# A change to a kernel

A Trainium2 kernel in raw Bass. Each change is traced through the code before it is run; then its result is given, and at the end why.

## The inputs

The reference program's inputs, by name, type and shape:

~~~text
x: float32 [4, 256, 256]
itok_BxS_13_99985: int32 [4, 256]
ctx_2048: float32 [4, 256, 256]
L0_attn_W_in: float32 [1344, 256]
L0_attn_conv_w: float32 [768, 4]
L0_attn_dt_bias: float32 [64]
L0_attn_A_log: float32 [64]
L0_attn_D: float32 [64]
L0_attn_norm_w: float32 [512]
L0_attn_W_out: float32 [256, 512]
L0_ffn_conv_w: float32 [256, 2]
L0_ffn_Wq: float32 [256, 128]
L0_ffn_Wk: float32 [256, 128]
L0_ffn_Wv: float32 [256, 256]
L0_ffn_Wg: float32 [256, 256]
L0_ffn_router_w: float32 [16, 16, 2]
L0_ffn_Wout: float32 [256, 256]
~~~

## The kernel

This version passes the check below. Parts that the changes do not touch are left out, as marked.

~~~python
from contextlib import ExitStack
import concourse.bass as bass
from concourse import mybir
ALU = mybir.AluOpType
ACT = mybir.ActivationFunctionType
F32 = mybir.dt.float32
I32 = mybir.dt.int32
BF16 = mybir.dt.bfloat16
AX_X = mybir.AxisListType.X
P = 128
B, L, D = 4, 256, 256
C = L // P
KD = D // P
HID, H, PH, N = 512, 64, 8, 128
MZ = HID // P
MX = (HID + 2 * N) // P
WIN = HID + MX * P + P
E = 4
VOCAB = 12500
EPS = 1e-5
QH, QK, QV = 16, 8, 16
DK, DV = 128, 256
PAIR_AT = [sum(B - d for d in range(lag)) for lag in range(B)]
NPAIR = sum(B - d for d in range(B))
LEVELS = [(128, 32), (32, 8), (8, 2), (2, 1)]
NL = len(LEVELS)
QUARTER = P // 4
SRC = [(lv, i) for lv in range(NL - 1) for i in range(1, 4)]
NS = len(SRC)
SEAM = NS + NL
NSLOT = SEAM + 1
EARLY = 8
BY_POOL = 4
USES = [NL, NL + 1]
NU = sum(USES)
SUMMED = [n - NL + 1 for n in USES]
NTERM = NU + C
# ... lines 38 to 64 left out
def decoder_layer(nc, t, out):
    ctx = ExitStack()
    with ctx:
        def sb(name, shape, dt=F32):
            return ctx.enter_context(nc.sbuf_tensor(name, shape, dt))
        def sem(name):
            return ctx.enter_context(nc.semaphore(name))
        PS = ctx.enter_context(nc.psum_tensor("PS", [P, 8, 512], F32))
# ... lines 73 to 78 left out
        a_log = sb("a_log", [P, 1])
        sign = sb("sign", [P, 1])
        ident = sb("ident_sb", [P, P])
        decay_m = sb("decay_m", [P, NSLOT + 1, P])
        cb_m = sb("cb_m", [P, NL, P])
        ctxw = sb("ctxw", [P, E, KD, D])
        w3 = sb("w3", [P, KD, 2 * DK + 2 * DV])
        conv3_w = sb("conv3_w", [P, KD, 2])
        rw = sb("rw", [P, QH, QV, 2])
        w_route = sb("w_route", [P, KD, QH])
        w_out3 = sb("w_out3", [P, KD, D])
        rot = sb("rot_sb", [P, C * B, 2, QK])
        mask = sb("mask", [P, E, B * L], BF16)
        st = sb("st", [P, B * C, 6])
        mv = sb("mv", [P, B * C, 2])
        ve = sb("ve", [P, B * C])
# ... lines 95 to 103 left out
        ARENA = 28100
        arena = sb("arena", [P, ARENA])
        def places(region, at, *shapes):
            views = []
            for shape in shapes:
                size = 1
                for n in shape:
                    size *= n
                assert at + size <= region.shape[1]
                v = region[:, at:at + size]
                names = "abcde"[:len(shape)]
                if len(shape) > 1:
                    v = v.rearrange(f"p ({' '.join(names)}) -> p {' '.join(names)}",
                                    **dict(zip(names[1:], shape[1:])))
                views.append(v)
                at += size
            return views
# ... lines 121 to 123 left out
        CHUNKS = B * NSLOT * C * H + C * NS * HID
        cbm, junk, xsd, srcx, coefd, yzT, sq, cbd, ms, rms, term = places(
            arena, CHUNKS, (C, NL + 1, P), (C, P), (C, HID), (HID,), (C, H), (C, MZ, P), (C, MZ, P),
            (C,), (C,), (C,), (NTERM, HID))
        h_sb, ids_f, ge_f, w_in = places(arena, CHUNKS, (2, C, D), (B * L,), (3, B * L // 2), (KD, WIN))
        ids = ids_f.bitcast(I32)
        ge = ge_f.bitcast(BF16)
        (h2, hm, st2, mv2, ve2, rs2, st3, mv3, ve3, rs3, q_all, k_all, v_all, g_all, delta, rwd, h3, sg, p,
         h3_prev, cacc, xc3, qk, ra, rb, wv_part, wv_mean, prod, pv, wl, eq, ind, th, cnt, sc, var, rsh, dev, osq) = places(
            arena, 0, (2, D), (E, KD, L), (2, 6), (2, 2), (2,), (2,), (2, 6), (2, 2), (2,), (2,),
            (C * B, DK), (C * B, DK), (C * B, DV), (C * B, DV), (C * B, QH), (DV,), (2, D), (KD, L), (KD, L),
            (C * 3, KD, P), (2, KD, P), (2, KD, P), (2, 2 * DK), (2, 2 * DK), (2, 2 * DK), (KD, DV), (KD, QH),
            (C, NPAIR * DK), (C, NPAIR * DV), (C, NPAIR * QH), (C, NPAIR * QH), (C, B * QH), (C, B * QH),
            (C, B * QH), (C, B * QH), (C, B * QH), (C, B * QH), (C, B * QH), (C, B * DV))
        assert 2 * D + E * KD * L + 64 <= 2 * NSLOT * C * H
        pm, ogT = places(zT_all.rearrange("p m t -> p (m t)"), 0, (E, KD, L), (C, B, KD, P))
        og, = places(xs_all.rearrange("p i n -> p (i n)"), 0, (C, B * DV))
        OUT_BANKS = ((2, 7), (3, 4))
        def after(b, per, k):
            return per * (b + 1) + k
        def before(b, per, k):
            return per * b + k
        sems = {}
        def counted(name, per):
            sems[name] = (sem(name), per)
            return sems[name][0]
        in_x = [sem(f"in_x{c}") for c in range(C)]
        in_ident, in_dt, in_w1, in_small, in_const, in_ids, in_late = (sem(n) for n in
            ("in_ident", "in_dt", "in_w1", "in_small", "in_const", "in_ids", "in_late"))
# ... lines 153 to 213 left out
        h3T_sb = counted("h3T_sb", 1)
        conv3 = counted("conv3", 2)
        xc3_ready = counted("xc3_ready", 1)
        pr_ps = counted("pr_ps", 2)
        pr_sb = counted("pr_sb", 3)
        rot_same = counted("rot_same", 1)
        rot_cross = counted("rot_cross", 1)
        rot_ready = counted("rot_ready", 2)
        dl_ready = counted("dl_ready", 1)
# ... lines 223 to 229 left out
        def prev_slot(j):
            return j + (j // 2 if isinstance(j, int) else 0)
        def by_rotated(ap):
            return ap.rearrange("p i (h d) -> p i h d", d=QK)
        def rotation(j, part, a, z):
            return rot[:, bass.ds(2 * j, 2), part, a:z].unsqueeze(2).broadcast_to([P, 2, 2 * QH, z - a])
        def two_positions(i):
            return slice(2 * i * DV, (2 * i + 2) * DV)
        def passes(eng, body):
            body(0, first=True, last=False)
            with eng.Fori(1, B - 1) as b:
                body(b, first=False, last=False)
            body(B - 1, first=False, last=True)
        def tok(ap, b):
            return ap[..., bass.ts(b, L)]
        def heads(ap):
            return ap.rearrange("p (h d) -> p h d", d=PH)
        def over_head(ap):
            return ap.unsqueeze(2).broadcast_to([P, H, PH])
        def levels_of(c):
            return [*range(NL)] if c == 0 else ["seam", *range(NL)]
        def by_block(ap, lv):
            par, blk = LEVELS[lv]
            return ap.rearrange("p (q i r) -> p i q r", i=4, r=blk)
        def product_bank(u):
            return 4 + (u % 2 if u > 1 else 1 - u)
        def terms(c):
            at = sum(USES[:c]) + c
            return [*range(at, at + USES[c] + 1)]
        block = ctx.enter_context(nc.Block())
        @block.sync
        def _(sp):
            for c in range(C):
                sp.dma_start(x_all[:, c * B:(c + 1) * B, :], t["x"][:, c * P:(c + 1) * P, :].rearrange("b p d -> p b d"))\
                    .then_inc(in_x[c], 16)
            sp.dma_start(ident[:, :], t["ident"]).then_inc(in_ident, 16)
            w_in_dram = t["w_in"].rearrange("(k p) n -> p k n", p=P)
            sp.dma_start(w_in[:, :, WIN - P:], w_in_dram[:, :, WIN - P:]).then_inc(in_dt, 16)
            sp.dma_start(dt_bias[:, :], t["dt_bias"]).then_inc(in_dt, 16)
            sp.dma_start(a_log[:, :], t["a_log"]).then_inc(in_dt, 16)
            sp.dma_start(sign[:, :], t["sign"]).then_inc(in_dt, 16)
            sp.dma_start(w_in[:, :, 0:WIN - P], w_in_dram[:, :, 0:WIN - P]).then_inc(in_w1, 16)
            sp.dma_start(conv_w[:, :, :], t["conv_w"].rearrange("(m p) k -> p m k", p=P)).then_inc(in_w1, 16)
            sp.dma_start(norm_w[:, :], t["norm_w"].rearrange("(m p) -> p m", p=P), allow_slow_non_contiguous=True).then_inc(in_small, 16)
            sp.dma_start(d_bc[:, :], t["d"].partition_broadcast(P)).then_inc(in_small, 16)
            sp.dma_start(w_out[:, :, :], t["w_out"].rearrange("(m p) n -> p m n", p=P)).then_inc(in_small, 16)
            sp.dma_start(decay_m[:, :, :], t["decay_masks"].rearrange("p (s j) -> p s j", j=P)).then_inc(in_const, 16)
            sp.dma_start(cb_m[:, :, :], t["cb_masks"].rearrange("p (s j) -> p s j", j=P)).then_inc(in_const, 16)
            for c in range(C):
                sp.dma_start(ids[:, c * B * P:(c + 1) * B * P].rearrange("p (b t) -> p b t", b=B),
                             t["ids"][:, c * P:(c + 1) * P].partition_broadcast(P)).then_inc(in_ids, 16)
            sp.dma_start(ctxw[:, :, :, :], t["ctxT"].rearrange("e (k p) n -> p e k n", p=P)).then_inc(in_late, 16)
            sp.dma_start(w3[:, :, :], t["w3"].rearrange("(k p) n -> p k n", p=P)).then_inc(in_late, 16)
            sp.dma_start(conv3_w[:, :, :], t["conv3_w"].rearrange("(k p) w -> p k w", p=P)).then_inc(in_late, 16)
            sp.dma_start(rw[:, :, :, :], t["router_w"].partition_broadcast(P)).then_inc(in_late, 16)
            sp.dma_start(w_out3[:, :, :], t["w_out3"].rearrange("(k p) n -> p k n", p=P)).then_inc(in_late, 16)
            sp.dma_start(rot[:, :, :, :], t["rot"].rearrange("p (i s d) -> p i s d", i=C * B, s=2)).then_inc(in_late, 16)
            for c in range(C):
                for i in range(2):
                    sp.wait_ge(out_ready, 2 * c + i + 1)
                    slots = slice(c * B + 2 * i, c * B + 2 * i + 2)
                    sp.dma_start(out[2 * i:2 * i + 2, c * P:(c + 1) * P, :].rearrange("b p d -> p b d"),
                                 x_all[:, slots, :]).then_inc(stored, 16)
            sp.wait_ge(stored, 16 * 2 * C)
        @block.tensor
        def _(pe):
# ... lines 296 to 316 left out
            def xbc_product(b):
                for q in range(MX // 2):
                    pe.wait_ge(taps, before(b, 18, 6 * q + 6))
                    for m in range(2):
                        for k in range(KD):
                            col = HID + (2 * q + m) * P
                            mm = pe.matmul(PS[:, 2 + q, m * L:(m + 1) * L], w_in[:, k, col:col + P],
                                           hT_all[:, k, bass.ts(b, L)], start=(k == 0), stop=(k == KD - 1))
                    mm.then_inc(xbc_ps, 1)
            def z_product(b):
                pe.wait_ge(z_sb, before(b, 1, 1))
                for m in range(MZ):
                    for k in range(KD):
                        mm = pe.matmul(PS[:, m // 2, (m % 2) * L:(m % 2 + 1) * L], w_in[:, k, m * P:(m + 1) * P],
                                       hT_all[:, k, bass.ts(b, L)], start=(k == 0), stop=(k == KD - 1))
                mm.then_inc(z_ps, 1)
# ... lines 333 to 359 left out
            def exponents(b):
                pe.wait_ge(ex_sb, before(b, 2, 2))
                EX = PS[:, 0:4, :].rearrange("p a (s c h) -> p (a s) c h", c=C, h=H)
# ... lines 363 to 405 left out
            def project(b, c):
                pe.wait_ge(yz_ready, after(b, C, c + 1))
                pe.wait_ge(x1_ready, after(b, C, c) if c else before(b, C, C))
                for m in range(MZ):
                    pe.matmul(PS[:, 7, 0:D], yzT[:, c, m, :], w_out[:, m, :], start=(m == 0), stop=(m == MZ - 1))
            def square_sum(b, c):
                pe.wait_ge(sq_ready, after(b, C, c + 1))
                for m in range(MZ):
                    mm = pe.matmul(PS[:, 7, D:D + 1], sq[:, c, m, :], ones[:, :], start=(m == 0), stop=(m == MZ - 1))
                mm.then_inc(o1_ps, 1)
            def expert_transpose(j):
                pe.wait_ge(hm_ready, before(j, 1, 1))
                pe.wait_ge(h2_ready, after(j, 1, 1))
                for c in range(C):
                    for k in range(KD):
                        mm = pe.transpose(PS[:, 0, k * L + c * P:k * L + (c + 1) * P],
                                          h2[:, c, k * P:(k + 1) * P], ident[:, :])
                mm.then_inc(h2T_ps, 1)
# ... lines 424 to 445 left out
            exponents(0)
            by_token(B - 1)
            pe.wait_ge(w_out_ready, 1)
            pe.wait_ge(taps, after(B - 1, 18, 18))
            pe.wait_ge(tok_sb, after(B - 1, 3, 3))
            passes(pe, chunks)
            pe.wait_ge(in_late, 96)
            def up(b, m):
                pe.wait_ge(hm_ready, after(b, 1, 1))
                pe.wait_ge(p_ready, before(b, 1, 1))
                for e in range(E):
                    for k in range(KD):
                        mm = pe.matmul(PS[:, 1, m * L:(m + 1) * L], ctxw[:, e, k, m * P:(m + 1) * P],
                                       hm[:, e, k, :], start=(e == 0 and k == 0), stop=(e == E - 1 and k == KD - 1))
                if m == KD - 1:
                    mm.then_inc(s_ps, 1)
            def down(b):
                pe.wait_ge(pm_ready, after(b, 1, 1))
                pe.wait_ge(pm_far_ready, after(b, 1, 1))
                pe.wait_ge(x2_ready, before(b, 1, 1))
                for c in range(C):
                    for e in range(E):
                        for k in range(KD):
                            mm = pe.matmul(PS[:, 2, c * D:(c + 1) * D], pm[:, e, k, c * P:(c + 1) * P],
                                           ctxw[:, e, k, :], start=(e == 0 and k == 0), stop=(e == E - 1 and k == KD - 1))
                mm.then_inc(y2_ps, 1)
            def retention_transpose(b):
                pe.wait_ge(h3T_sb, before(b, 1, 1))
                pe.wait_ge(h3_ready, after(b, 1, 1))
                for c in range(2):
                    for k in range(KD):
                        mm = pe.transpose(PS[:, 3, (c * KD + k) * P:(c * KD + k + 1) * P],
                                          h3[:, c, k * P:(k + 1) * P], ident[:, :])
                mm.then_inc(h3T_ps, 1)
            def queries_values(b):
                pe.wait_ge(xc3_ready, after(b, 1, 1))
                pe.wait_ge(pr_sb, before(b, 3, 3))
                pe.wait_ge(dl_ready, before(b, 1, 1))
                pe.wait_ge(set3, 6)
                for c in range(2):
                    for k in range(KD):
                        pe.matmul(PS[:, 4 + c, :], xc3[:, c, k, :], w3[:, k, 0:2 * DK + DV],
                                  start=(k == 0), stop=(k == KD - 1))
                for c in range(2):
                    for k in range(KD):
                        mm = pe.matmul(PS[:, 7, c * QH:(c + 1) * QH], xc3[:, c, k, :], w_route[:, k, :],
                                       start=(k == 0), stop=(k == KD - 1))
                mm.then_inc(pr_ps, 1)
            def output_gates(b):
                for c in range(2):
                    for k in range(KD):
                        mm = pe.matmul(PS[:, 6, c * DV:(c + 1) * DV], xc3[:, c, k, :],
                                       w3[:, k, 2 * DK + DV:], start=(k == 0), stop=(k == KD - 1))
                mm.then_inc(pr_ps, 1)
            def experts(b, first, last):
                up(b, 0)
                if first:
                    sum_terms(B - 1, 1)
                else:
                    retention_transpose(b - 1)
                up(b, 1)
                if not first:
                    queries_values(b - 1)
                    if not last:
                        output_gates(b - 1)
                if not last:
                    expert_transpose(b + 1)
                if first:
                    project(B - 1, 1)
                    square_sum(B - 1, 1)
                down(b)
                if last:
                    output_gates(b - 1)
            passes(pe, experts)
            retention_transpose(B - 1)
            queries_values(B - 1)
            output_gates(B - 1)
            pe.wait_ge(x2_ready, after(B - 1, 1, 1))
            pe.wait_ge(dl_ready, after(B - 1, 1, 1))
            for c in range(C):
                for i in range(2):
                    pe.wait_ge(og_ready, 2 * c + i + 1)
                    if c:
                        pe.wait_ge(ogT_sb, i + 1)
                    for b in range(2):
                        for k in range(KD):
                            col = (b * KD + k) * P
                            mm = pe.transpose(PS[:, i, col:col + P],
                                              og[:, c, 2 * i * DV + col:2 * i * DV + col + P], ident[:, :])
                    mm.then_inc(ogT_ps, 1)
                if c:
                    pe.wait_ge(pr_sb, after(B - 1, 3, 3))
                for i in range(2):
                    pe.wait_ge(ogT_sb, 2 * c + i + 1)
                    for b in range(2):
                        for k in range(KD):
                            mm = pe.matmul(PS[:, OUT_BANKS[c][i], b * D:(b + 1) * D], ogT[:, c, 2 * i + b, k, :],
                                           w_out3[:, k, :], start=(k == 0), stop=(k == KD - 1))
                    mm.then_inc(o3_ps, 1)
        @block.scalar
        def _(act):
# ... lines 547 to 551 left out
            with act.Fori(0, B // 2) as pair:
                for i in range(2):
                    act.wait_ge(hT_ps, after(pair, 2, i + 1))
                    act.wait_ge(in_ident, 16)
                    act.activation(hT_all[:, :, bass.ds((2 * pair + i) * L, L)],
                                   PS[:, 6 + i, :].rearrange("p (k t) -> p k t", k=KD), ACT.Copy).then_inc(hT_sb, 1)
            act.wait_ge(in_dt, 64)
            for i in range(2):
# ... lines 560 to 569 left out
            def copy_by_token(b):
                for c in range(C):
                    act.wait_ge(tok_ps, after(b, 3, c + 1))
                    act.wait_ge(in_w1, 32)
                    act.activation(xs_all[:, b * C + c, :], PS[:, 7 - c, :], ACT.Copy).then_inc(tok_sb, 1)
                act.wait_ge(tok_ps, after(b, 3, 3))
                act.wait_ge(in_w1, 32)
# ... lines 577 to 603 left out
            EX = PS[:, 0:4, :].rearrange("p a (s c h) -> p (a s) (c h)", c=C, h=H)
            def decays(b):
                ex = ex_all[:, b, :, :, :].rearrange("p s c h -> p s (c h)")
                act.wait_ge(ex_ps, after(b, 2, 1))
                act.wait_ge(in_w1, 32)
                act.activation(ex[:, 0:EARLY], EX[:, 0:EARLY], ACT.Exp).then_inc(ex_sb, 1)
                act.wait_ge(ex_ps, after(b, 2, 2))
                act.wait_ge(in_w1, 32)
                act.activation(ex[:, EARLY:NSLOT], EX[:, EARLY:NSLOT], ACT.Exp).then_inc(ex_sb, 1)
            def squares(b, c):
                act.wait_ge(o1_ps, before(b, C, c + 1))
                act.wait_ge(yz_ready, after(b, C, c + 1))
                act.activation(sq[:, c, :, :], yzT[:, c, :, :], ACT.Square).then_inc(sq_ready, 1)
            def seam_copy(b):
                act.wait_ge(p_taken, before(b, NU, USES[0] + 1))
                act.wait_ge(in_w1, 32)
                act.activation(cbm[:, 1, NL, :], cb_all[:, b, C, :], ACT.Copy).then_inc(seam_ready, 1)
            def diagonal(b, c):
                act.wait_ge(coef_ready, before(b, C, c + 1))
                act.wait_ge(diag_ready, after(b, C, c + 1))
                act.activation(junk[:, c, :], junk[:, c, :], ACT.Copy, accum_out=cbd[:, c:c + 1]).then_inc(diag_sum, 1)
            def chunks(b, first, last):
                seam_copy(b)
# ... lines 627 to 640 left out
            def expert_silu(b):
                act.wait_ge(p_ready, before(b, 1, 1))
                act.wait_ge(s_ps, after(b, 1, 1))
                act.activation(sg[:, :, :], PS[:, 1, :].rearrange("p (k t) -> p k t", k=KD), ACT.Silu)\
                   .then_inc(sg_ready, 1)
            def retention_silu(j):
                act.wait_ge(pr_ps, before(j, 2, 2))
                act.wait_ge(conv3, after(j, 2, 2))
                act.activation(xc3[:, :, :, :], cacc[:, :, :, :], ACT.Silu).then_inc(xc3_ready, 1)
                act.wait_ge(in_late, 96)
                act.activation(h3_prev[:, prev_slot(j) + 1, :, :],
                               PS[:, 3, KD * P:].rearrange("p (k t) -> p k t", k=KD), ACT.Copy).then_inc(h3T_sb, 1)
            def retention_parts(j):
                act.wait_ge(rot_ready, before(j, 2, 2))
                act.wait_ge(pr_ps, after(j, 2, 1))
                act.activation(qk[:, :, 0:DK], PS[:, 4:6, 0:DK], ACT.Silu)
                act.activation(qk[:, :, DK:2 * DK], PS[:, 4:6, DK:2 * DK], ACT.Copy).then_inc(pr_sb, 1)
                act.activation(v_all[:, bass.ds(2 * j, 2), :], PS[:, 4:6, 2 * DK:2 * DK + DV], ACT.Copy)\
                   .then_inc(pr_sb, 1)
                act.wait_ge(pr_ps, after(j, 2, 2))
                act.activation(g_all[:, bass.ds(2 * j, 2), :], PS[:, 6, :].rearrange("p (i n) -> p i n", i=2), ACT.Silu)\
                   .then_inc(pr_sb, 1)
            def scores(c):
                act.wait_ge(dl_ready, after(2 * c + 1, 1, 1))
                act.activation(th[:, c, :], delta[:, c * B:(c + 1) * B, :].rearrange("p b h -> p (b h)"), ACT.Tanh,
                               scale=0.5).then_inc(th_ready, 1)
            def head_squares(c):
                for i in range(2):
                    act.wait_ge(oc_ready, 2 * c + i + 1)
                    act.activation(osq[:, c, two_positions(i)], pv[:, c, two_positions(i)], ACT.Square)\
                       .then_inc(osq_ready, 1)
            def copy_ogT(c):
                for i in range(2):
                    act.wait_ge(ogT_ps, 2 * c + i + 1)
                    act.activation(ogT[:, c, 2 * i:2 * i + 2, :, :].rearrange("p b k t -> p (b k t)"), PS[:, i, :],
                                   ACT.Copy).then_inc(ogT_sb, 1)
            def head_deviations(c):
                act.wait_ge(hvar_ready, c + 1)
                act.activation(dev[:, c, :], var[:, c, :], ACT.Sqrt, scale=1.0 / QV, bias=eps_col[:, :])\
                   .then_inc(dev_ready, 1)
            def experts(b, first, last):
                if not first:
                    retention_silu(b - 1)
                expert_silu(b)
                if last:
                    scores(0)
                if not first:
                    retention_parts(b - 1)
# ... lines 689 to 700 left out
        def _(pool):
# ... lines 702 to 752 left out
            def inverse_rms(b, c):
                pool.wait_ge(ms_ready, after(b, C, c + 1))
                pool.tensor_tensor(rms[:, c:c + 1], ms[:, c:c + 1], mhalf[:, 0:1], ALU.pow).then_inc(rms_ready, 1)
            def expert_rstd(b):
                pool.wait_ge(ln2, after(b, 5, 5))
                pool.tensor_tensor(rs2[:, :], ve2[:, :], mhalf[:, 0:2], ALU.pow).then_inc(rs2_ready, 1)
# ... lines 759 to 778 left out
            passes(pool, chunks)
            def retention_rstd(j):
                pool.wait_ge(ln3, after(j, 5, 5))
                pool.tensor_tensor(rs3[:, :], ve3[:, :], mhalf[:, 0:2], ALU.pow).then_inc(rs3_ready, 1)
            def mask_products(j):
                pool.wait_ge(y2_ps, before(j, 1, 1))
                pool.wait_ge(p_ready, after(j, 1, 1))
                pool.wait_ge(in_const, 32)
                for e in range(E // 2, E):
                    ins = pool.tensor_tensor(pm[:, e, :, :], p[:, :, :],
                                             mask[:, e, bass.ts(j, L)].unsqueeze(1).broadcast_to([P, KD, L]), ALU.mult)
                ins.then_inc(pm_far_ready, 1)
            def rotate_across(j):
                pool.wait_ge(pr_sb, after(j, 3, 1))
                pool.wait_ge(in_const, 32)
                for a, z, other in ((0, QK // 2, QK // 2), (QK // 2, QK, 0)):
                    ins = pool.tensor_tensor(by_rotated(rb)[:, :, :, a:z],
                                             by_rotated(qk)[:, :, :, other:other + QK // 2], rotation(j, 1, a, z), ALU.mult)
                ins.then_inc(rot_cross, 1)
            def own_position(c):
                pool.wait_ge(rot_ready, after(2 * c + 1, 2, 2))
                pool.tensor_tensor(prod[:, c, 0:B * DK].rearrange("p (b n) -> p b n", b=B),
                                   q_all[:, c * B:(c + 1) * B, :], k_all[:, c * B:(c + 1) * B, :], ALU.mult)\
                    .then_inc(prod0_ready, 1)
            def far_values(c):
                pool.wait_ge(pr_sb, after(2 * c + 1, 3, 2))
                pool.wait_ge(wl_ready, c + 1)
                for lag in (B - 1, B - 2):
                    at, n = PAIR_AT[lag], B - lag
                    pool.tensor_tensor(pv[:, c, at * DV:(at + n) * DV].rearrange("p (h d) -> p h d", d=QV),
                                       v_all[:, c * B:c * B + n, :].rearrange("p b (h d) -> p (b h) d", d=QV),
                                       wl[:, c, at * QH:(at + n) * QH].unsqueeze(2).broadcast_to([P, n * QH, QV]),
                                       ALU.mult).then_inc(pv_pool, 1)
                pool.wait_ge(pv_pool, 2 * (c + 1))
                far, near = PAIR_AT[B - 1] * DV, (PAIR_AT[B - 2] + 1) * DV
                pool.tensor_tensor(pv[:, c, near:near + DV], pv[:, c, near:near + DV], pv[:, c, far:far + DV], ALU.add)\
                    .then_inc(pv_far, 1)
            def gated(c):
                pool.wait_ge(pr_sb, after(2 * c + 1, 3, 3))
                for i in range(2):
                    pool.wait_ge(oc_ready, 2 * c + i + 1)
                    pool.tensor_tensor(og[:, c, two_positions(i)], pv[:, c, two_positions(i)],
                                       g_all[:, c * B + 2 * i:c * B + 2 * i + 2, :].rearrange("p b n -> p (b n)"),
                                       ALU.mult).then_inc(ocg_ready, 1)
            def experts(b, first, last):
                if not last:
                    expert_rstd(b + 1)
                if not first:
                    retention_rstd(b - 1)
                if last:
                    own_position(0)
                mask_products(b)
                if first:
                    inverse_rms(B - 1, 1)
                if last:
                    far_values(0)
                if not first:
                    rotate_across(b - 1)
                if last:
                    retention_rstd(B - 1)
            passes(pool, experts)
            gated(0)
            rotate_across(B - 1)
            own_position(1)
            far_values(1)
            gated(1)
        @block.vector
        def _(dve):
# ... lines 847 to 858 left out
            dve.wait_ge(v_setup, B * C + 1)
            dve.tensor_scalar(ve[:, :], mv[:, :, 1], EPS, None, ALU.add).then_inc(var_ready, 1)
            dve.wait_ge(rstd_ready, 1)
            with dve.Fori(0, B // 2) as pair:
# ... lines 863 to 870 left out
            for i in range(2):
                dve.wait_ge(dt_ps, i + 1)
                dve.wait_ge(sp_act, i + 1)
                dve.tensor_scalar(dt_raw[:, i * 2 * L:(i + 1) * 2 * L], PS[:, i, :], dt_bias[:, :], 0.0,
                                  ALU.add, ALU.max).then_inc(sp_dve, 1)
            dve.wait_ge(sp_act, 5)
            dve.tensor_tensor(avec[:, :], avec[:, :], sign[:, :], ALU.mult).then_inc(sp_dve, 1)
            dve.wait_ge(sp_dve, 3)
            dve.tensor_tensor(dt_raw[:, :], dt_raw[:, :], sp1[:, :], ALU.add).then_inc(sp_dve, 1)
            dve.wait_ge(sp_dve, 4)
            dve.tensor_scalar(dt_raw[:, :], dt_raw[:, :], avec[:, :], None, ALU.mult).then_inc(dtT_ready, 1)
# ... lines 882 to 899 left out
            def dt_xs(b, c):
                i = b * C + c
                dve.wait_ge(src0_ready, before(b, 4, 2 * c + 2))
                dve.tensor_tensor(heads(xsd[:, c, :]), heads(xs_all[:, i, :]), over_head(dtok_all[:, i, 0:H]),
                                  ALU.mult).then_inc(xsd_ready, 1)
            def decayed(b, c, slots):
                dve.wait_ge(xsd_ready, after(b, C, c + 1))
                dve.wait_ge(ex_sb, after(b, 2, 2 if slots[-1] >= EARLY else 1))
                for s in slots:
                    ins = dve.tensor_tensor(heads(src[:, c, s, :]), heads(xsd[:, c, :]),
                                            over_head(ex_all[:, b, s, c, :]), ALU.mult)
                    if s == NS - 1:
                        ins.then_inc(src1_ready, 1)
            def decayed_to_end(b):
                dve.wait_ge(xsd_ready, after(b, C, 1))
                dve.wait_ge(ex_sb, after(b, 2, 2))
                dve.tensor_tensor(heads(srcx), heads(xsd[:, 0, :]), over_head(ex_all[:, b, SEAM, 0, :]),
                                  ALU.mult).then_inc(srcx_ready, 1)
            def own_factor(b, c):
                dve.wait_ge(diag_sum, after(b, C, c + 1))
                dve.scalar_tensor_tensor(coefd[:, c, :], dtok_all[:, b * C + c, 0:H], cbd[:, c:c + 1], d_bc[:, :],
                                         ALU.mult, ALU.add).then_inc(coef_ready, 1)
            def own_term(b, c):
                dve.wait_ge(yT_ps, before(b, C, c + 1))
                dve.wait_ge(coef_ready, after(b, C, c + 1))
                dve.tensor_tensor(heads(term[:, terms(c)[0], :]), heads(xs_all[:, b * C + c, :]),
                                  over_head(coefd[:, c, :]), ALU.mult).then_inc(own_ready, 1)
            def take(b, c, j, lv):
                u = sum(USES[:c]) + j
                slot = SEAM if lv == "seam" else NS + lv
                dve.wait_ge(ex_sb, after(b, 2, 2))
                dve.wait_ge(p_ps, after(b, NU, u + 1))
                dve.tensor_tensor(heads(term[:, terms(c)[1 + j], :]), heads(PS[:, product_bank(u), :]),
                                  over_head(ex_all[:, b, slot, c, :]), ALU.mult).then_inc(p_taken, 1)
            def gate(b, c):
                dve.wait_ge(o1_ps, before(b, C, c + 1))
                dve.wait_ge(yT_ps, after(b, C, c + 1))
                dve.tensor_tensor(yzT[:, c, :, :], PS[:, 6, :].rearrange("p (m t) -> p m t", m=MZ),
                                  zT_all[:, :, bass.ds((b * C + c) * P, P)], ALU.mult).then_inc(yz_ready, 1)
            def mean_square(b, c):
                dve.wait_ge(o1_ps, after(b, C, c + 1))
                dve.tensor_scalar(ms[:, c:c + 1], PS[:, 7, D:D + 1], 1.0 / HID, EPS, ALU.mult, ALU.add)\
                    .then_inc(ms_ready, 1)
            def residual(b, c):
                i = b + c * B
                dve.wait_ge(rms_ready, after(b, C, c + 1))
                dve.scalar_tensor_tensor(x_all[:, i, :], PS[:, 7, 0:D], rms[:, c:c + 1], x_all[:, i, :],
                                         ALU.mult, ALU.add).then_inc(x1_ready, 1)
# ... lines 948 to 956 left out
            def normalise(b, rstd_done, moments, rstd, done, dst):
                dve.wait_ge(rstd_done, after(b, 1, 1))
                for c in range(C):
                    ins = dve.tensor_scalar(dst[:, c, :], x_all[:, b * C + c, :], moments[:, c, 0:1], rstd[:, c:c + 1],
                                            ALU.subtract, ALU.mult)
                ins.then_inc(done, 1)
            def mask_tokens(b):
                dve.wait_ge(h2T_ps, after(b, 1, 1))
                for e in range(E):
                    ins = dve.tensor_tensor(hm[:, e, :, :], PS[:, 0, :].rearrange("p (k t) -> p k t", k=KD),
                                            mask[:, e, bass.ts(b, L)].unsqueeze(1).broadcast_to([P, KD, L]), ALU.mult)
                ins.then_inc(hm_ready, 1)
# ... lines 969 to 1018 left out
            def expert_residual(b):
                dve.wait_ge(y2_ps, after(b, 1, 1))
                dve.tensor_tensor(x_all[:, bass.ts(b, C), :], PS[:, 2, :].rearrange("p (c n) -> p c n", c=C),
                                  x_all[:, bass.ts(b, C), :], ALU.add).then_inc(x2_ready, 1)
            def convolve(j):
                now = PS[:, 3, :].rearrange("p (i k t) -> p i k t", i=2, k=KD)
                dve.wait_ge(h3T_sb, before(j, 1, 1))
                dve.wait_ge(h3T_ps, after(j, 1, 1))
                for k in range(KD):
                    ins = dve.tensor_scalar(cacc[:, :, k, :], now[:, :, k, :], conv3_w[:, k, 1:2], None, ALU.mult)
                ins.then_inc(conv3, 1)
                dve.wait_ge(conv3, after(j, 2, 1))
                for i in range(2):
                    for k in range(KD):
                        prev = now[:, 0, k, :] if i else h3_prev[:, prev_slot(j), k, :]
                        ins = dve.scalar_tensor_tensor(cacc[:, i, k, :], prev, conv3_w[:, k, 0:1], cacc[:, i, k, :],
                                                       ALU.mult, ALU.add)
                ins.then_inc(conv3, 1)
            def route(j):
                dve.wait_ge(pr_ps, after(j, 2, 1))
                dve.tensor_copy(delta[:, bass.ds(2 * j, 2), :], PS[:, 7, 0:2 * QH].rearrange("p (i h) -> p i h", i=2))\
                   .then_inc(dl_ready, 1)
            def rotate_same(j):
                dve.wait_ge(pr_sb, after(j, 3, 1))
                dve.tensor_tensor(by_rotated(ra), by_rotated(qk), rotation(j, 0, 0, QK), ALU.mult).then_inc(rot_same, 1)
            def rotated(j):
                dve.wait_ge(rot_same, after(j, 1, 1))
                dve.wait_ge(rot_cross, after(j, 1, 1))
                for part, dst in enumerate((q_all, k_all)):
                    own = slice(part * DK, (part + 1) * DK)
                    dve.tensor_tensor(dst[:, bass.ds(2 * j, 2), :], ra[:, :, own], rb[:, :, own], ALU.add)\
                       .then_inc(rot_ready, 1)
            def router_and_values():
                wv = w3[:, :, 2 * DK:2 * DK + DV]
                dve.tensor_tensor(rwd.rearrange("p (h d) -> p h d", h=QH), rw[:, :, :, 1], rw[:, :, :, 0],
                                  ALU.subtract).then_inc(set3, 1)
                dve.wait_ge(set3, 1)
                dve.tensor_tensor(wv_part, wv, rwd.unsqueeze(1).broadcast_to([P, KD, DV]), ALU.mult).then_inc(set3, 1)
                for k in range(KD):
                    ins = dve.tensor_reduce(wv_mean[:, k, :], by_head(wv[:, k, :], QV), AX_X, ALU.add)
                ins.then_inc(set3, 1)
                dve.wait_ge(set3, 3)
                for k in range(KD):
                    ins = dve.tensor_reduce(w_route[:, k, :], by_head(wv_part[:, k, :], QV), AX_X, ALU.add)
                ins.then_inc(set3, 1)
                for k in range(KD):
                    dve.scalar_tensor_tensor(by_head(wv[:, k, :], QV), over(wv_mean[:, k, :], QH, QV), -1.0 / QV,
                                             by_head(wv[:, k, :], QV), ALU.mult, ALU.add).then_inc(set3, 1)
            n_links = [0]
            def link(ins):
                n_links[0] += 1
                ins.then_inc(chain3, 1)
                dve.wait_ge(chain3, n_links[0])
            def by_head(ap, width):
                return ap.rearrange("p (h d) -> p h d", d=width)
            def by_slot(ap, width):
                return ap.rearrange("p b (h d) -> p (b h) d", d=width)
            def over(ap, n, width):
                return ap.unsqueeze(2).broadcast_to([P, n, width])
            def choices(c):
                s0 = c * B
                dve.wait_ge(dl_ready, after(2 * c + 1, 1, 1))
                link(dve.tensor_scalar(ind[:, c, :], delta[:, s0:s0 + B, :].rearrange("p b h -> p (b h)"), 0.0, None,
                                       ALU.is_gt))
# ... lines 1083 to 1116 left out
            def weigh(c, lag):
                s0, at, n = c * B, PAIR_AT[lag], B - lag
                dve.wait_ge(pr_sb, after(2 * c + 1, 3, 2))
                link(dve.tensor_tensor(by_head(pv[:, c, at * DV:(at + n) * DV], QV),
                                       by_slot(v_all[:, s0:s0 + n, :], QV),
                                       over(wl[:, c, at * QH:(at + n) * QH], n * QH, QV), ALU.mult))
            def sum_values(c, lag):
                assert B == 4
                at, n = PAIR_AT[lag], B - lag
                if lag == B - 2:
                    dve.wait_ge(pv_far, c + 1)
                dve.tensor_tensor(pv[:, c, lag * DV:B * DV], pv[:, c, lag * DV:B * DV],
                                  pv[:, c, at * DV:(at + n) * DV], ALU.add).then_inc(oc_ready, 1)
                dve.wait_ge(oc_ready, 2 * c + lag)
            def scale_heads(c):
                v, r = var[:, c, :], rsh[:, c, :]
                for i in range(2):
                    dve.wait_ge(osq_ready, 2 * c + i + 1)
                    ins = dve.tensor_reduce(v[:, 2 * i * QH:(2 * i + 2) * QH], by_head(osq[:, c, two_positions(i)], QV), AX_X,
                                            ALU.add)
                ins.then_inc(hvar_ready, 1)
                dve.wait_ge(dev_ready, c + 1)
                link(dve.reciprocal(r, dev[:, c, :]))
                dve.wait_ge(ocg_ready, 2 * c + 2)
                for i in range(2):
                    part = by_head(og[:, c, two_positions(i)], QV)
                    dve.tensor_tensor(part, part, over(r[:, 2 * i * QH:(2 * i + 2) * QH], 2 * QH, QV), ALU.mult)\
                        .then_inc(og_ready, 1)
            def retention_residual(c):
                for i in range(2):
                    dve.wait_ge(o3_ps, 2 * c + i + 1)
                    rows = x_all[:, c * B + 2 * i:c * B + 2 * i + 2, :]
                    dve.tensor_tensor(rows, PS[:, OUT_BANKS[c][i], :].rearrange("p (b n) -> p b n", n=D), rows,
                                      ALU.add).then_inc(out_ready, 1)
            def experts(b, first, last):
                if first:
                    dve.wait_ge(x1_ready, after(B - 1, C, 1))
                if not last:
                    statistics(b + 1, ln2, st2, mv2, ve2)
                    normalise(b + 1, rs2_ready, mv2, rs2, h2_ready, h2)
                if not first:
                    expert_residual(b - 1)
                    dve.wait_ge(x2_ready, after(b - 1, 1, 1))
                    dve.memset(ve3[:, :], 0.0)
                    statistics(b - 1, ln3, st3, mv3, ve3)
                    normalise(b - 1, rs3_ready, mv3, rs3, h3_ready, h3)
                if not first:
                    convolve(b - 1)
                gate_up(b)
                if first:
                    mean_square(B - 1, 1)
                if last:
                    choices(0)
                    pair_weights(0)
                if not last:
                    mask_tokens(b + 1)
                if first:
                    residual(B - 1, 1)
                    for c in range(C):
                        dve.memset(h3_prev[:, 3 * c, :, :], 0.0)
                    router_and_values()
                    dve.wait_ge(x1_ready, after(B - 1, C, C))
                else:
                    if last:
                        weigh(0, 0)
                    route(b - 1)
                    rotate_same(b - 1)
                    rotated(b - 1)
            gate(B - 1, 1)
            dve.wait_ge(in_late, 96)
            passes(dve, experts)
            expert_residual(B - 1)
            dve.wait_ge(x2_ready, after(B - 1, 1, 1))
            statistics(B - 1, ln3, st3, mv3, ve3)
            normalise(B - 1, rs3_ready, mv3, rs3, h3_ready, h3)
            weigh(0, 1)
            convolve(B - 1)
            sum_values(0, 1)
            sum_values(0, 2)
            scale_heads(0)
            route(B - 1)
            rotate_same(B - 1)
            choices(1)
            rotated(B - 1)
# ... lines 1201 to 1208 left out
_INS = {
# ... lines 1210 to 1213 left out
def kernel(x, itok_BxS_13_99985, ctx_2048, L0_attn_W_in, L0_attn_conv_w, L0_attn_dt_bias, L0_attn_A_log, L0_attn_D,
# ... lines 1215 to 1235 left out
    t = {k: nc.dram_tensor(f"in_{k}", a.shape, mybir.dt.from_np(a.dtype), kind="ExternalInput").ap()
         for k, a in arrays.items()}
    out = nc.dram_tensor("out", (B, L, D), F32, kind="ExternalOutput").ap()
# ... lines 1239 to 1242 left out
~~~

## The check

Each version is built for the chip and then run in the instruction-level simulator with its race detector on. The run must end, and the outputs must be finite and agree with the reference within bounds. A version can fail by a data race, a semaphore race, a deadlock, NaN or inf, wrong values, a read of memory that it has not written, or a refusal by the build. The simulator fills memory that was never written with NaN and refuses most reads of bytes that still belong to an earlier tile.

## Change 1, to the kernel above

~~~diff
--- before.py
+++ after.py
@@ -82,10 +82,10 @@
         decay_m = sb("decay_m", [P, NSLOT + 1, P])
         cb_m = sb("cb_m", [P, NL, P])
         ctxw = sb("ctxw", [P, E, KD, D])
-        w3 = sb("w3", [P, KD, 2 * DK + 2 * DV])
+        w_qkr = sb("w_qkr", [P, KD, 2 * DK + QH])
+        w_vg = sb("w_vg", [P, KD, 2 * DV])
         conv3_w = sb("conv3_w", [P, KD, 2])
         rw = sb("rw", [P, QH, QV, 2])
-        w_route = sb("w_route", [P, KD, QH])
         w_out3 = sb("w_out3", [P, KD, D])
         rot = sb("rot_sb", [P, C * B, 2, QK])
         mask = sb("mask", [P, E, B * L], BF16)
@@ -138,7 +138,7 @@
         assert 2 * D + E * KD * L + 64 <= 2 * NSLOT * C * H
         pm, ogT = places(zT_all.rearrange("p m t -> p (m t)"), 0, (E, KD, L), (C, B, KD, P))
         og, = places(xs_all.rearrange("p i n -> p (i n)"), 0, (C, B * DV))
-        OUT_BANKS = ((2, 7), (3, 4))
+        OUT_BANKS = ((2, 3), (4, 5))
         def after(b, per, k):
             return per * (b + 1) + k
         def before(b, per, k):
@@ -279,7 +279,8 @@
                 sp.dma_start(ids[:, c * B * P:(c + 1) * B * P].rearrange("p (b t) -> p b t", b=B),
                              t["ids"][:, c * P:(c + 1) * P].partition_broadcast(P)).then_inc(in_ids, 16)
             sp.dma_start(ctxw[:, :, :, :], t["ctxT"].rearrange("e (k p) n -> p e k n", p=P)).then_inc(in_late, 16)
-            sp.dma_start(w3[:, :, :], t["w3"].rearrange("(k p) n -> p k n", p=P)).then_inc(in_late, 16)
+            for dst, a, z in ((w_qkr[:, :, 0:2 * DK], 0, 2 * DK), (w_vg[:, :, :], 2 * DK, 2 * DK + 2 * DV)):
+                sp.dma_start(dst, t["w3"][:, a:z].rearrange("(k p) n -> p k n", p=P)).then_inc(in_late, 16)
             sp.dma_start(conv3_w[:, :, :], t["conv3_w"].rearrange("(k p) w -> p k w", p=P)).then_inc(in_late, 16)
             sp.dma_start(rw[:, :, :, :], t["router_w"].partition_broadcast(P)).then_inc(in_late, 16)
             sp.dma_start(w_out3[:, :, :], t["w_out3"].rearrange("(k p) n -> p k n", p=P)).then_inc(in_late, 16)
@@ -449,7 +450,7 @@
             pe.wait_ge(taps, after(B - 1, 18, 18))
             pe.wait_ge(tok_sb, after(B - 1, 3, 3))
             passes(pe, chunks)
-            pe.wait_ge(in_late, 96)
+            pe.wait_ge(in_late, 112)
             def up(b, m):
                 pe.wait_ge(hm_ready, after(b, 1, 1))
                 pe.wait_ge(p_ready, before(b, 1, 1))
@@ -477,25 +478,21 @@
                         mm = pe.transpose(PS[:, 3, (c * KD + k) * P:(c * KD + k + 1) * P],
                                           h3[:, c, k * P:(k + 1) * P], ident[:, :])
                 mm.then_inc(h3T_ps, 1)
-            def queries_values(b):
+            def queries_keys(b):
                 pe.wait_ge(xc3_ready, after(b, 1, 1))
                 pe.wait_ge(pr_sb, before(b, 3, 3))
                 pe.wait_ge(dl_ready, before(b, 1, 1))
                 pe.wait_ge(set3, 6)
                 for c in range(2):
                     for k in range(KD):
-                        pe.matmul(PS[:, 4 + c, :], xc3[:, c, k, :], w3[:, k, 0:2 * DK + DV],
-                                  start=(k == 0), stop=(k == KD - 1))
+                        mm = pe.matmul(PS[:, 4 + c, 0:2 * DK + QH], xc3[:, c, k, :], w_qkr[:, k, :],
+                                       start=(k == 0), stop=(k == KD - 1))
+                mm.then_inc(pr_ps, 1)
+            def values_gates(b):
                 for c in range(2):
                     for k in range(KD):
-                        mm = pe.matmul(PS[:, 7, c * QH:(c + 1) * QH], xc3[:, c, k, :], w_route[:, k, :],
+                        mm = pe.matmul(PS[:, 6 + c, :], xc3[:, c, k, :], w_vg[:, k, :],
                                        start=(k == 0), stop=(k == KD - 1))
-                mm.then_inc(pr_ps, 1)
-            def output_gates(b):
-                for c in range(2):
-                    for k in range(KD):
-                        mm = pe.matmul(PS[:, 6, c * DV:(c + 1) * DV], xc3[:, c, k, :],
-                                       w3[:, k, 2 * DK + DV:], start=(k == 0), stop=(k == KD - 1))
                 mm.then_inc(pr_ps, 1)
             def experts(b, first, last):
                 up(b, 0)
@@ -505,9 +502,9 @@
                     retention_transpose(b - 1)
                 up(b, 1)
                 if not first:
-                    queries_values(b - 1)
+                    queries_keys(b - 1)
                     if not last:
-                        output_gates(b - 1)
+                        values_gates(b - 1)
                 if not last:
                     expert_transpose(b + 1)
                 if first:
@@ -515,13 +512,13 @@
                     square_sum(B - 1, 1)
                 down(b)
                 if last:
-                    output_gates(b - 1)
+                    values_gates(b - 1)
             passes(pe, experts)
             retention_transpose(B - 1)
-            queries_values(B - 1)
-            output_gates(B - 1)
+            queries_keys(B - 1)
+            values_gates(B - 1)
             pe.wait_ge(x2_ready, after(B - 1, 1, 1))
-            pe.wait_ge(dl_ready, after(B - 1, 1, 1))
+            pe.wait_ge(h3T_sb, after(B - 1, 1, 1))
             for c in range(C):
                 for i in range(2):
                     pe.wait_ge(og_ready, 2 * c + i + 1)
@@ -534,7 +531,8 @@
                                               og[:, c, 2 * i * DV + col:2 * i * DV + col + P], ident[:, :])
                     mm.then_inc(ogT_ps, 1)
                 if c:
-                    pe.wait_ge(pr_sb, after(B - 1, 3, 3))
+                    pe.wait_ge(pr_sb, after(B - 1, 3, 1))
+                    pe.wait_ge(dl_ready, after(B - 1, 1, 1))
                 for i in range(2):
                     pe.wait_ge(ogT_sb, 2 * c + i + 1)
                     for b in range(2):
@@ -647,7 +645,7 @@
                 act.wait_ge(pr_ps, before(j, 2, 2))
                 act.wait_ge(conv3, after(j, 2, 2))
                 act.activation(xc3[:, :, :, :], cacc[:, :, :, :], ACT.Silu).then_inc(xc3_ready, 1)
-                act.wait_ge(in_late, 96)
+                act.wait_ge(in_late, 112)
                 act.activation(h3_prev[:, prev_slot(j) + 1, :, :],
                                PS[:, 3, KD * P:].rearrange("p (k t) -> p k t", k=KD), ACT.Copy).then_inc(h3T_sb, 1)
             def retention_parts(j):
@@ -655,10 +653,9 @@
                 act.wait_ge(pr_ps, after(j, 2, 1))
                 act.activation(qk[:, :, 0:DK], PS[:, 4:6, 0:DK], ACT.Silu)
                 act.activation(qk[:, :, DK:2 * DK], PS[:, 4:6, DK:2 * DK], ACT.Copy).then_inc(pr_sb, 1)
-                act.activation(v_all[:, bass.ds(2 * j, 2), :], PS[:, 4:6, 2 * DK:2 * DK + DV], ACT.Copy)\
-                   .then_inc(pr_sb, 1)
                 act.wait_ge(pr_ps, after(j, 2, 2))
-                act.activation(g_all[:, bass.ds(2 * j, 2), :], PS[:, 6, :].rearrange("p (i n) -> p i n", i=2), ACT.Silu)\
+                act.activation(v_all[:, bass.ds(2 * j, 2), :], PS[:, 6:8, 0:DV], ACT.Copy).then_inc(pr_sb, 1)
+                act.activation(g_all[:, bass.ds(2 * j, 2), :], PS[:, 6:8, DV:2 * DV], ACT.Silu)\
                    .then_inc(pr_sb, 1)
             def scores(c):
                 act.wait_ge(dl_ready, after(2 * c + 1, 1, 1))
@@ -832,10 +829,10 @@
                     inverse_rms(B - 1, 1)
                 if last:
                     far_values(0)
+                if last:
+                    retention_rstd(B - 1)
                 if not first:
                     rotate_across(b - 1)
-                if last:
-                    retention_rstd(B - 1)
             passes(pool, experts)
             gated(0)
             rotate_across(B - 1)
@@ -1036,7 +1033,7 @@
                 ins.then_inc(conv3, 1)
             def route(j):
                 dve.wait_ge(pr_ps, after(j, 2, 1))
-                dve.tensor_copy(delta[:, bass.ds(2 * j, 2), :], PS[:, 7, 0:2 * QH].rearrange("p (i h) -> p i h", i=2))\
+                dve.tensor_copy(delta[:, bass.ds(2 * j, 2), :], PS[:, 4:6, 2 * DK:2 * DK + QH])\
                    .then_inc(dl_ready, 1)
             def rotate_same(j):
                 dve.wait_ge(pr_sb, after(j, 3, 1))
@@ -1049,7 +1046,7 @@
                     dve.tensor_tensor(dst[:, bass.ds(2 * j, 2), :], ra[:, :, own], rb[:, :, own], ALU.add)\
                        .then_inc(rot_ready, 1)
             def router_and_values():
-                wv = w3[:, :, 2 * DK:2 * DK + DV]
+                wv = w_vg[:, :, 0:DV]
                 dve.tensor_tensor(rwd.rearrange("p (h d) -> p h d", h=QH), rw[:, :, :, 1], rw[:, :, :, 0],
                                   ALU.subtract).then_inc(set3, 1)
                 dve.wait_ge(set3, 1)
@@ -1059,7 +1056,7 @@
                 ins.then_inc(set3, 1)
                 dve.wait_ge(set3, 3)
                 for k in range(KD):
-                    ins = dve.tensor_reduce(w_route[:, k, :], by_head(wv_part[:, k, :], QV), AX_X, ALU.add)
+                    ins = dve.tensor_reduce(w_qkr[:, k, 2 * DK:], by_head(wv_part[:, k, :], QV), AX_X, ALU.add)
                 ins.then_inc(set3, 1)
                 for k in range(KD):
                     dve.scalar_tensor_tensor(by_head(wv[:, k, :], QV), over(wv_mean[:, k, :], QH, QV), -1.0 / QV,
@@ -1174,16 +1171,16 @@
                     residual(B - 1, 1)
                     for c in range(C):
                         dve.memset(h3_prev[:, 3 * c, :, :], 0.0)
-                    router_and_values()
                     dve.wait_ge(x1_ready, after(B - 1, C, C))
+                elif last:
+                    weigh(0, 0)
                 else:
-                    if last:
-                        weigh(0, 0)
                     route(b - 1)
                     rotate_same(b - 1)
                     rotated(b - 1)
             gate(B - 1, 1)
-            dve.wait_ge(in_late, 96)
+            dve.wait_ge(in_late, 112)
+            router_and_values()
             passes(dve, experts)
             expert_residual(B - 1)
             dve.wait_ge(x2_ready, after(B - 1, 1, 1))
@@ -1191,6 +1188,9 @@
             normalise(B - 1, rs3_ready, mv3, rs3, h3_ready, h3)
             weigh(0, 1)
             convolve(B - 1)
+            route(B - 2)
+            rotate_same(B - 2)
+            rotated(B - 2)
             sum_values(0, 1)
             sum_values(0, 2)
             scale_heads(0)
~~~

### Trace

1. Hunks in order.
- Allocation: `w3` and `w_route` become `w_qkr` [P,2,272] and `w_vg` [P,2,512]. The total is unchanged at 768+16 columns per k.
- `OUT_BANKS` goes from ((2,7),(3,4)) to ((2,3),(4,5)).
- Sync: one `w3` load becomes two. `in_late` waits go from 96 to 112 on PE, ACT and DVE.
- PE: `queries_keys` writes banks 4 and 5, columns 0:272, then increments `pr_ps`. `values_gates` writes all of banks 6 and 7, then increments `pr_ps`. In the tail, `h3T_sb` replaces the first `dl_ready` wait; for c=1 it waits `pr_sb` part 1 and `dl_ready`.
- ACT: values and gates are both read from banks 6:8 after the second `pr_ps`.
- Pool: in the last trip `retention_rstd(B - 1)` comes before `rotate_across(2)`.
- DVE: `route` reads `PS[:, 4:6, 2 * DK:2 * DK + QH]`. `router_and_values` runs before `passes`. Batch 2's route and rotation move behind `convolve(B - 1)`.

2. Do the late loads add up? They are ctxw, w_qkr, w_vg, conv3_w, rw, w_out3 and rot: seven loads at 16, which is 112. The DMA fills `w_qkr` columns 0:256; DVE's reduce fills 256:272 before `set3` reaches 6 (1 rwd, 2 wv_part, 3 wv_mean, 4 route, 5 and 6 centred values). PE has `pe.wait_ge(set3, 6)` before its first read. Every byte of both new operands has a writer and an ordered reader.

3. Does the early `router_and_values` overwrite live arena bytes? NSLOT is 14 and NS is 9, so the exponent part has 7168 columns, CHUNKS is 16384, and 7168 to 16384 has the size of the C×NS×HID sources. Adding up the expert views puts `rwd` at 8872..9128, `wv_part` at 14760..15272 and `wv_mean` at 15272..15304. All three lie in that source area. By then DVE has passed `gate(B - 1, 1)`, which waits for `yT_ps` of batch 3, c=1, and its earlier `take` calls waited `p_ps` of each product. PE's products of batch 3 have therefore finished. `product`, `first_sources` and `sum_terms` are left out, but the sums still using `term` (21638 up) are elsewhere. `yzT`, `sq` and `rms` also start above 18000. No overlap with live data appears.

4. The old place of `router_and_values` made `set3` = 6 imply that `residual(B-1,1)` had read bank 7. Does the first `values_gates(0)` still follow that read? `queries_keys(0)` waits `xc3_ready`; ACT raises it after `conv3`; DVE raises `conv3` in trip b=1, after `residual` in trip 0 and its wait on `x1_ready`. The VectorE queue is FIFO, so the chain holds through `pe.wait_ge(xc3_ready, after(b, 1, 1))`.

5. Reuse of banks by PE. For j=0 the `before` values are 3 for `pr_sb` and 1 for `dl_ready`, the second form counting one preloaded batch. For j=1, `pr_sb` before(1,3,3)=6 means ACT has read banks 4 to 7 of j=0, and `dl_ready` before(1,1,1)=2 means DVE has read the routing columns. For j=3 the same waits cover j=2. PE writes are fenced from both readers.

6. Does the moved work deadlock at the end? Last trip on PE: `queries_keys(2)` needs route(1), already done in trip 2; then `down(3)`, then `values_gates(2)`. ACT's `retention_parts(2)` takes q and k, then waits for the values; its `expert_silu(3)`, which leads to `down(3)`, is earlier, so it does not hold up `down(3)`. Pool runs `far_values(0)`, then `retention_rstd(3)` after DVE's `statistics(3)`, then `rotate_across(2)`. DVE runs `normalise(3)`, `convolve(3)`, `route(2)`, `rotated(2)`; the last needs `rot_cross` from Pool, which by then needs only `pr_sb`. PE's `queries_keys(3)` needs route(2), behind `convolve(3)`, which needs only `retention_transpose(3)`. The ACT tail is left out, but nothing printed closes a cycle.

7. Rotation buffers over the delay: ACT rewrites `qk` for j=3 only after `act.wait_ge(rot_ready, before(j, 2, 2))`, that is rotated(2). Pool writes `rb` for j=3 after `pr_sb` of j=3, hence after it too. `choices(0)` needs route(0) and route(1), not route(2).

8. Output banks. Bank 2 is released by `x2_ready`; bank 3 by `h3T_sb`, whose ACT copy follows both `conv3` increments; banks 4 and 5 by `pr_sb` part 1 and `dl_ready`. All four are fenced for PE.

9. Now banks 4 and 5 seen from their two readers. After `mm.then_inc(pr_ps, 1)` in `queries_keys`, ACT runs `act.wait_ge(pr_ps, after(j, 2, 1))` and reads `PS[:, 4:6, 0:DK]`, then `PS[:, 4:6, DK:2 * DK]`. DVE runs `dve.wait_ge(pr_ps, after(j, 2, 1))` and reads `PS[:, 4:6, 2 * DK:2 * DK + QH]`. Is there any edge between those reads?
For j=0 both wait for the same value, after(0,2,1)=3. ACT's other wait is `rot_ready` before(0,2,2), about the previous batch. DVE waits `pr_sb` only afterwards, in `rotate_same`. ACT never waits `dl_ready` of j before these reads; `scores` waits for it only for odd j, and in the last trip for j=1. So neither read is ordered with the other, for j=0 as for j=1. Before the change route read bank 7 and ACT read 4 to 6, so the two engines were on separate banks.

10. Do disjoint columns and two reads excuse this? The Trainium skill's PSUM page says any two engines on one bank and quadrant collide, ScalarE read against VectorE read included and disjoint columns included; it raises an error and readers mostly get wrong data. The operands span all 128 partitions, so all quadrants coincide. Both engines are released by the same increment. The printed code elsewhere holds such pairs apart: DVE waits `sp_act` before reading the same dt banks, and ACT's copy from bank 3 follows `conv3`. Here no wait does that job.

11. j=2 softens but does not remove it: route(2) runs late, after `convolve(3)`, with ACT likely finished, yet still without an edge. For j=3 the route and ACT's `retention_parts(3)` again start from one `pr_ps` value, though the unseen ACT tail sets the exact moment.

12. Weighing. Arena, weights, counts and the reordered tail close. The one fault found is the unordered ACT and DVE access to PSUM banks 4 and 5, first met at j=0 in trip b=1. The forecast is a PSUM bank conflict reported by the race check; the remaining doubt is whether a pair of reads is reported.

Verdict before the run: it fails with a data race (chance of passing: 24 in 100).

### Result

The version failed with a data race.

~~~text
PsumBankConflict: PSUM bank conflict (core 0): DVE READ(PS) and the earlier Activation READ(PS) both use PSUM bank 4, partitions 0-31, and nothing orders them: the earlier instruction is Activation instruction #96 and engine DVE is only synchronized with Activation instructions through #94.
Prior Instruction I-1426 : ACT Activation out=[dt.float32@arena_set+13352:[[28100, 128], [256, 2], [1, 128]]] in=[dt.float32@PS_set+2176:[[4096, 128], [512, 2], [1, 128]], 0, 1, 0] func=ActivationFunctionType.Copy  update:S[pr_sb]++1
Current Instruction I-2801 : DVE TensorCopy out=[dt.float32@arena_set:R[DVE_tmp_2808][[28100, 128], [1, 32]]] in=[dt.float32@PS_set+2304:[[4096, 128], [512, 2], [1, 16]]]  update:S[dl_ready]++1
~~~

## Trying a fix

Step 9 found this: Activation I-1426 copies the second half of `qk`, DVE I-2801 is `route`, both in bank 4. DVE knows Activation through #94, not #96. `route` needs `pr_sb` part 1 first; `rotate_same` already waits for it directly afterwards.

~~~diff
--- before.py
+++ after.py
@@ -1034,4 +1034,5 @@
             def route(j):
                 dve.wait_ge(pr_ps, after(j, 2, 1))
+                dve.wait_ge(pr_sb, after(j, 3, 1))
                 dve.tensor_copy(delta[:, bass.ds(2 * j, 2), :], PS[:, 4:6, 2 * DK:2 * DK + QH])\
                    .then_inc(dl_ready, 1)
~~~

The count comes from ACT's second read of banks 4 and 5, behind its first in the queue, so `route` follows both for every j. Only `dl_ready` moves later. In the last printed trip `scores(0)` needs batch 1, already routed. The left-out ACT tail is the main risk: `scores(1)` ahead of `retention_parts(B - 1)` would now deadlock, though the reverse order is likely. Another conflict that this stop hid is possible too. Chance of passing: 77 in 100.

The patched version passed the check.

The run confirms that the added wait orders the two reads in this simulation; it was not run on a chip. The patch cures the fault and gives up only the overlap of `route` with ACT's reads of banks 4 and 5. "Only `dl_ready` moves later" is false: the read of the routing columns moves too. The deadlock risk was a guess at the left-out ACT tail; none appeared.

## Why change 1 failed

The deciding rule is in the Trainium skill's PSUM page: two engines may not touch one PSUM bank and quadrant at once. In the change, ACT and `route` both wait for the same `pr_ps` count, and a shared wait on TensorE's semaphore puts no order between its two waiters.

The old kernel was protected because `route` read `PS[:, 7, 0:2 * QH]` while ACT read banks 4 to 6.

If the two reads overlap in time on the chip, they raise `PSUM_COLLISION`, and the colliding readers mostly get wrong data.

The trace in hindsight. Step 9 decided it, and step 10 applied the bank rule. The result settles the doubt in step 12 whether a pair of reads is reported.

Step 6 is false in its "only", without effect, in "which needs only `retention_transpose(3)`": `convolve(3)` waits `h3T_sb` at before(3, 1, 1) = 4 as well as `h3T_ps` at 5. ACT raises the former in `retention_silu(2)`, and `retention_transpose(3)` itself waits for the same value, so the extra wait adds nothing and no cycle follows.

112 for `in_late` and 6 for `set3` recount correctly. Step 3 leans on left-out product lines, step 10's `sp_act` example on left-out ACT lines, and step 11 leaves j=3 to the unseen tail. The patched version now makes `route(B - 1)` wait for that tail as well, and its run ended without a deadlock.

To carry over. When a change makes two engines access one PSUM bank and quadrant, even in disjoint columns and even if both only read, check that their accesses are ordered with each other; waiting for the same matmul increment puts no order between the two accesses that follow it.
